# A change to a kernel

A Trainium2 kernel in raw Bass. Each change is traced through the code before it is run; then its result is given, and at the end why.

## The inputs

The reference program's inputs, by name, type and shape:

~~~text
x: float32 [12500, 128]
src: int32 [412500]
dst: int32 [412500]
edge_attr_64: float32 [412500, 64]
edge_weight: float32 [412500]
L0_gnn_W_msg_w: float32 [128, 192]
L0_gnn_W_msg_b: float32 [128]
L0_gnn_W_msg2_w: float32 [128, 128]
L0_gnn_W_msg2_b: float32 [128]
L0_gnn_W_apply_w: float32 [128, 256]
L0_gnn_W_apply_b: float32 [128]
L1_gnn_W_self: float32 [128, 128]
L1_gnn_b_self: float32 [128]
L1_gnn_W_nb: float32 [128, 128]
L1_gnn_b_nb: float32 [128]
L1_gnn_gamma: float32 [128]
L1_gnn_beta: float32 [128]
~~~

## The kernel

This version passes the check below. Parts that the changes do not touch are left out, as marked.

~~~python
import concourse.bass as bass
from concourse import mybir
from contextlib import ExitStack
F32 = mybir.dt.float32
BF16 = mybir.dt.bfloat16
I32 = mybir.dt.int32
ALU = mybir.AluOpType
ACT = mybir.ActivationFunctionType
AX = mybir.AxisListType
ds = bass.ds
P = 128
N = 12500
E = 412500
DE = 64
G = 4
T = -(-E // (P * G)) * G
EP = T * P
NG = T // G
NBODY = NG // 8
NPOOL = -(-NG // 8)
NPAIR = -(-NPOOL // 2)
NTF, NREST = divmod(N, P)
NBATCH = -(-(N + P) // (P * G))
NT = NBATCH * G
NP = NT * P
LEN = EP // P
PARTS = 8
FINAL = [min(T, (E - N + (c + 1) * G * P - 1) // P + 1) for c in range(NBATCH)]
X1_AT = -(-FINAL[0] // G) + 3
LAST_BODIES = X1_AT // 8
BIG = 3.4028234e38
LN_EPS = 1e-5
NORM_EPS = 1e-9
FILLS = -(-T // 512)
WS = ["wn", "wa1", "w2", "wa2", "wself", "wnb"]
BS = ["b_msg", "b2", "b_apply", "b_self", "b_nb", "gamma", "beta"]
def gnn(nc, x, edge_t, src_ring, dst_halo, dst_tiles, tile_base, weight_flat, mats, we, rows, out):
    p_table = nc.dram_tensor("p_table", (NP, P), F32, kind="Internal").ap()
    h_table = nc.dram_tensor("h_table", (NP, P), F32, kind="Internal").ap()
    ht_rows = nc.dram_tensor("ht_rows", (NBATCH * P, G * P), F32, kind="Internal").ap()
    self_rows = nc.dram_tensor("self_rows", (NP, P), F32, kind="Internal").ap()
    coef_flat = [nc.dram_tensor(n, (EP,), F32, kind="Internal").ap() for n in ("inv_flat", "alpha_flat")]
    with ExitStack() as ctx:
        def sb(name, shape, dt=F32):
            return ctx.enter_context(nc.sbuf_tensor(name, shape, dt))
        def sem(name):
            return ctx.enter_context(nc.semaphore(name))
        acc = sb("acc", [P, NP])
        xq = sb("xq", [P, NT, P])
        work = sb("work", [P, (10 * G + T // P + 1) * P])
        dloc = sb("dloc", [P, T])
        coef = sb("coef", [P, T])
        base = sb("base", [1, T], I32)
        rows_ring = sb("rows_ring", [P, 8 * G, P])
        idx = sb("idx", [P, 2, 16 * G], I32)
        onehot = sb("onehot", [P, 2, G * P])
        wmat = sb("wmat", [P, len(WS), P])
        we_sb = sb("we_sb", [2 * DE, P])
        brow = sb("brow", [P, len(BS), P])
        ident = sb("ident", [P, P])
        iota = sb("iota", [P, P])
        ones_b = sb("ones_b", [P, P], BF16)
        bias3 = sb("bias3", [P, 4, P], BF16)
        onec = sb("onec", [P, 1])
        zeroc = sb("zeroc", [P, 1])
        eps = sb("eps", [P, 1])
        unit_eps = sb("unit_eps", [P, 1])
        stat6 = sb("stat6", [P, NT, 6])
        mean = sb("mean", [P, NT])
        var = sb("var", [P, NT])
        sc_a = sb("sc_a", [P, NT])
# ... lines 72 to 77 left out
        def bias_rows(n):
            return bias3[:, bias_at[n]:bias_at[n] + 1, :].to_broadcast([P, G, P])
        def over4(n):
            return brow[:, BS.index(n):BS.index(n) + 1, :].to_broadcast([P, G, P])
        def four(ap):
            return ap.rearrange("p (t f) -> p t f", f=P)
        def flat(ap):
            return ap.rearrange("p t f -> p (t f)")
        def tiles(ap):
            return [ap[:, t * P:(t + 1) * P] for t in range(G)]
        def batch(c):
            return ds(c * (G * P), G * P)
        def q_rows(c):
            return xq[:, ds(c * G, G), :]
        def q_tile(c, t):
            return flat(xq[:, ds(c * G + t, 1), :])
        def u_tile(c, t):
            return acc[:, ds(c * (G * P) + t * P, P)]
        def of_tile(arr, c, t):
            return arr[:, ds(c * G + t, 1)]
        def scan_arrays(room):
            halo = room[:, 0:LEN + 2].bitcast(I32)
            eq = room[:, 3 * LEN + 2:3 * LEN + 2 + (LEN + 2) // 2].bitcast(BF16)[:, 0:LEN + 1]
            return halo, room[:, 0:LEN], room[:, LEN + 2:2 * LEN + 2], room[:, 2 * LEN + 2:3 * LEN + 2], eq
# ... lines 102 to 115 left out
        banks = [ctx.enter_context(nc.psum_tensor(f"bank{i}", [P, G * P], F32)) for i in range(8)]
# ... lines 117 to 121 left out
        names = """weights_loaded counts_in_loaded soft_in_loaded tile_arrays_loaded pad_zeroed constants_made
# ... lines 123 to 126 left out
            scalars_staged scalars_turned coef_filled sums_zeroed0 dloc_ready x_reloaded
            counts_made m1t_in_psum m1t_ready m2_in_psum m2_ready onehot0_ready sums0_in_psum sums0_added
            ht_loaded pre_in_psum pre_added x1_in_psum x1_added var1_ready root1_ready scale1_ready h2_ready sums_zeroed1
            h2_turned h2t_ready self_in_psum self_ready
# ... lines 131 to 133 left out
        S = {n: sem(n) for n in names}
# ... lines 135 to 137 left out
        s_x = [sem(f"x_loaded_{n}") for n in range(-(-NBATCH // 3))]
        s_rows = [[sem(f"rows{layer}_gathered_{k}") for k in range(8)] for layer in range(2)]
        s_idx = [S2["idx0_loaded"], S2["idx1_loaded"]]
        block = ctx.enter_context(nc.Block())
        def later(c, lag=1):
            return not isinstance(c, int) or c >= lag
        def each(eng, count, body):
            body(0)
            with eng.Fori(1, count) as c:
                body(c)
        def rounds(eng, body, slots, lag=0):
            for c in range(slots):
                body(c, c, 0)
            with eng.Fori(1, NBATCH // slots) as i:
                for h in range(slots):
                    body(slots * i + h, h, i)
            for c in range(NBATCH // slots * slots, NBATCH + lag):
                body(c, c % slots, c // slots)
        def pairs(eng, body, lag=0):
            rounds(eng, body, 2, lag)
        def used(slots, h):
            return (NBATCH - 1 - h) // slots + 1
        def has(c, lag=0):
            return not isinstance(c, int) or 0 <= c - lag < NBATCH
        def before(c, h, i):
            return c - 1, 1 - h, (i if h else i - 1)
        def bodies(eng, body, between=(), beside=None):
            between = dict(between)
            body(0)
            at = 1
            for stop in [*sorted(between), PRE]:
                for i in range(at, stop):
                    body(i)
                at = stop
                if stop in between:
                    between[stop]()
            beside = beside or body
            for i in range(PRE, PRE + NBATCH):
                beside(i)
            for i in range(PRE + NBATCH, NPOOL + 1):
                body(i)
        def closing(i, k, step):
            if isinstance(i, int) and i >= LAST_BODIES:
                step(8 * i + k - X1_AT)
        def live(i, k, lag):
            return not isinstance(i, int) or 0 <= 8 * i + k - lag < NG
        class Order:
            def __init__(self, eng, s):
                self.eng, self.s, self.start, self.n = eng, s, 0, 0
            def mark(self, ins):
                self.n += 1
                ins.then_inc(self.s, 1)
                return self.start + self.n
            def after(self, value):
                self.eng.wait_ge(self.s, value)
            def link(self, ins):
                self.n += 1
                ins.then_inc(self.s, 1)
                self.eng.wait_ge(self.s, self.start + self.n)
            def rounds(self, body, slots):
                start = self.start + self.n
                def counted(c, h, i):
                    self.start, self.n = start + c, 0
                    body(c, h, i)
                    assert self.n == 1
                rounds(self.eng, counted, slots)
                self.start, self.n = start + NBATCH, 0
        CHUNKS1 = [*(range(c, c + 2) for c in range(0, 20, 2)), *(range(c, c + 1) for c in range(20, NBATCH))]
        def columns(arr, chunk):
            return arr[:, chunk[0] * G:(chunk[-1] + 1) * G]
        STRIDE = 4
        at_step = [1 + STRIDE * (n + 1) for n in range(11)]
        PRE = at_step[-1] + 6
        PARTS0 = [range(c, min(c + 3, NBATCH)) for c in range(0, NBATCH, 3)]
        @block.sync
        def _(sp):
            def tiled(table, t0, t1):
                return table[t0 * P:t1 * P, :].rearrange("(t p) f -> p t f", p=P)
            def table_rows(table, c):
                return table[ds(c * (G * P), G * P), :].rearrange("(t p) f -> p t f", p=P)
            def load_x(n):
                t0, t1 = PARTS0[n][0] * G, min((PARTS0[n][-1] + 1) * G, NTF)
                sp.dma_start(xq[:, t0:t1, :], tiled(x, t0, t1)).then_inc(s_x[n], 16)
            load_x(0)
            sp.dma_start(brow[:, :, :].rearrange("p k f -> p (k f)"), rows.partition_broadcast(P)).then_inc(S["rows_loaded"], 16)
# ... lines 223 to 234 left out
            def store_p(c, h, i):
                if has(c):
                    sp.wait_ge(S["ht0_ready"], c + 1)
                    sp.dma_start(ht_rows[ds(c * P, P), :], ht0[h]).then_inc(S2["ht_stored"][h], 16)
                if has(c, 1):
                    c, h, i = before(c, h, i)
                    sp.wait_ge(S["p_ready"], c + 1)
                    sp.dma_start(table_rows(p_table, c), four(p_out[h])).then_inc(S2["p_stored"][h], 16)
            pairs(sp, store_p, lag=1)
            def store_scalars(n):
                sp.wait_ge(S["scalars_ready"], 2 * PARTS) if n else sp.wait_ge(S["counts_made"], 1)
                tot = (cnt_arrays, soft_arrays)[n][3]
                sp.dma_start(coef_flat[n].rearrange("(p l) -> p l", p=P), tot).then_inc(S["scalars_stored"], 16)
            def stage_scalars(n):
                whole = T // P
                sp.wait_ge(S["scalars_stored"], 16 * n + 16)
                sp.dma_start(stage[:, 0:whole, :], coef_flat[n][0:whole * P * P].rearrange("(b t e) -> t b e", t=P, e=P)).then_inc(S["scalars_staged"], 16)
                sp.dma_start(stage[0:T - whole * P, whole, :], coef_flat[n][whole * P * P:EP].rearrange("(t e) -> t e", e=P)).then_inc(S["scalars_staged"], 16)
            def load_idx(layer, pair):
                h = (pair + layer) % 2
                sp.dma_start(idx[:, h, :], src_ring[pair, :, :]).then_inc(s_idx[layer][h], 16)
            def loads0(i):
                edges0(i, i - PRE if isinstance(i, int) and 0 <= i - PRE < NBATCH else None)
            def load_pre(c):
                if later(c):
                    sp.wait_ge(S["pre_added"], c)
                sp.dma_start(ht_in, ht_rows[ds(c * P, P), :]).then_inc(S["ht_loaded"], 16)
                if not isinstance(c, int) or c < NBATCH - 1:
                    sp.dma_start(xq[:, ds(c * G, G), :], table_rows(x, c)).then_inc(S["x_reloaded"], 16)
                else:
                    sp.dma_start(xq[:, NTF - 1, :], x[(NTF - 1) * P:NTF * P, :]).then_inc(S["x_reloaded"], 16)
                    sp.dma_start(xq[0:NREST, NTF, :], x[NTF * P:N, :]).then_inc(S["x_reloaded"], 16)
            def edges0(i, beside=None):
                for chunk in range(4 * i, min(4 * i + 4, -(-NG // 2))):
                    if chunk >= 4:
                        sp.wait_ge(S["m1t_in_psum"], 2 * chunk - 6)
                    sp.dma_start(ef_ring[chunk % 4], edge_t[chunk, :, :]).then_inc(S2["edges_loaded"][chunk % 4], 16)
                if i >= 2 and i % 2 == 0 and i // 2 + 1 < NPAIR:
                    sp.wait_ge(S["m1t_in_psum"], 8 * i)
                    load_idx(0, i // 2 + 1)
                if beside is not None:
                    load_pre(beside)
            def load_soft():
                sp.wait_ge(S["coef_filled"], FILLS)
                sp.dma_start(soft_arrays[0], dst_halo).then_inc(S["soft_in_loaded"], 16)
                sp.dma_start(wgt, weight_flat.rearrange("(p l) -> p l", p=P)).then_inc(S["soft_in_loaded"], 16)
# ... lines 281 to 286 left out
            def reuse_x():
                sp.wait_ge(S["pad_zeroed"], 2)
                stage_scalars(1)
                loads0(PRE)
            for stop, what in ((2, load_soft), (at_step[-1] + 1, lambda: store_scalars(1)), (PRE, reuse_x)):
                for i in range(at, stop):
                    loads0(i)
# ... lines 294 to 303 left out
            def next_idx(i):
                if i >= 2 and i % 2 == 0 and i // 2 + 1 < NPAIR:
                    sp.wait_ge(S["sums1_in_psum"], 8 * i)
                    load_idx(1, i // 2 + 1)
            def beside1(c, h, i):
                if has(c):
                    if later(c, 2):
                        sp.wait_ge(S["h2_turned"], c - 1)
                    sp.dma_start(four(h2_in[h]), table_rows(h_table, c)).then_inc(S2["h2_loaded"][h], 16)
                if has(c, 2):
                    sp.wait_ge(S["self_ready"], c - 1)
                    sp.dma_start(table_rows(self_rows, c - 2), four(self_out[h])).then_inc(S2["self_stored"][h], 16)
                next_idx(c)
# ... lines 317 to 321 left out
            def load_self(c):
                if c >= 4:
                    sp.wait_ge(S["u_ready"], c - 3)
                sp.dma_start(four(self_in[c % 4]), table_rows(self_rows, c)).then_inc(S2["self_loaded"][c % 4], 16)
            def store_out(c):
                sp.wait_ge(S["fin_ready"], c + 1)
                done = S2["out_stored"][c % 4]
                if (c + 1) * G > NTF:
                    for t in range(c * G, NTF):
                        sp.dma_start(out[t * P:(t + 1) * P, :], four(fin[c % 4])[:, t - c * G, :]).then_inc(done, 16)
                    sp.dma_start(out[NTF * P:N, :], four(fin[c % 4])[0:NREST, NTF - c * G, :]).then_inc(done, 16)
                else:
                    sp.dma_start(table_rows(out, c), four(fin[c % 4])).then_inc(done, 16)
            for c in range(4):
                load_self(c)
            for i in range(NBATCH + 2, NPOOL):
                next_idx(i)
            ahead = 14
# ... lines 340 to 349 left out
        def _(pool):
# ... lines 351 to 362 left out
            def gather(layer, table, i):
# ... lines 364 to 368 left out
                for h in range(2):
                    for k in range(4):
                        if later(i):
                            pool.wait_ge(used, 8 * i + 4 * h + k - 7)
                        if h + k == 0 or later(i):
                            pool.sem_inc(S["pool_turns"], 1)
                        if not live(i, 4 * h + k, 0):
                            break
                        for j in range(G):
# ... lines 378 to 396 left out
        def _(act):
            act.wait_ge(S["constants_made"], 7)
            def root0(n):
                act.wait_ge(S["var0_ready"], n + 1)
                act.activation(columns(sc_a, PARTS0[n]), columns(var, PARTS0[n]), ACT.Sqrt, bias=eps[:, :], scale=1.0 / P).then_inc(S["root0_ready"], 1)
# ... lines 402 to 413 left out
                        act.wait_ge(S["p_in_psum"], c1 - 1)
                        act.wait_ge(S2["ht_stored"][h1], 16 * (c1 // 2))
                    act.activation(ht0[h1], ps_z[h1][:, :], ACT.Relu).then_inc(S["ht0_ready"], 1)
                if 0 <= c - 2 < NBATCH:
                    c2 = c - 2
                    act.wait_ge(S["p_in_psum"], c2 + 1)
                    if c2 >= 2:
                        act.wait_ge(S2["p_stored"][h], 16 * (c2 // 2))
                    act.activation(p_out[h], ps_m1t[h][:, :], ACT.Copy).then_inc(S["p_ready"], 1)
            root0(0)
            for n, part in enumerate(PARTS0):
                if n + 1 < len(PARTS0):
                    root0(n + 1)
                for c in part:
                    table_p(c)
            table_p(NBATCH)
            table_p(NBATCH + 1)
            def fill(n):
                for q in range(FILLS):
                    act.wait_ge(S["scalars_turned"], n * FILLS + q + 1)
                    width = min(512, T - 512 * q)
                    act.activation(coef[:, 512 * q:512 * q + width], ps_m1t[q % 2][:, 0:width], ACT.Copy).then_inc(S["coef_filled"], 1)
            def clear(a, z):
                act.activation(acc[:, a:z], zeroc[:, :].to_broadcast([P, z - a]), ACT.Copy).then_inc(S["sums_zeroed0"], 1)
            act.wait_ge(S["limits0_made"], 1)
            clear(0, LEN + 2)
            act.wait_ge(S["counts_made"], 1)
            clear(LEN + 2, 2 * LEN + 2)
            clear(3 * LEN + 2, NP)
            act.wait_ge(S["dloc_ready"], 1)
            act.wait_ge(S["scalars_stored"], 16)
            clear(2 * LEN + 2, 3 * LEN + 2)
            fill(0)
            def layer0(i):
                for k in range(8):
                    if live(i, k, 0):
                        g, slot = 8 * i + k, k % 2
                        act.wait_ge(S["m1t_in_psum"], g + 1)
                        if later(g, 2):
                            act.wait_ge(S["m2_in_psum"], g - 1)
                        act.activation(m1t_sb[slot], ps_m1t[slot][:, :], ACT.Relu).then_inc(S["m1t_ready"], 1)
                    if live(i, k, 1):
                        g, slot = 8 * i + k - 1, (k + 1) % 2
                        act.wait_ge(S["m2_in_psum"], g + 1)
                        if later(g, 2):
                            act.wait_ge(S["sums0_in_psum"], g - 1)
                        act.activation(m2_sb[slot], ps_m2[slot][:, :], ACT.Relu).then_inc(S["m2_ready"], 1)
                    closing(i, k, x1_step)
            def x1_step(s):
                for n, chunk in enumerate(CHUNKS1):
                    if chunk[-1] == s - 3:
                        act.wait_ge(S["var1_ready"], n + 1)
                        act.activation(columns(sc_a, chunk), columns(var, chunk), ACT.Sqrt, bias=eps[:, :], scale=1.0 / P).then_inc(S["root1_ready"], 1)
                c = s - 6
                if 0 <= c < NBATCH:
                    h, n = c % 2, [c in chunk for chunk in CHUNKS1].index(True)
                    act.wait_ge(S["scale1_ready"], n + 1)
                    if c >= 2:
                        act.wait_ge(S2["h2_stored"][h], 16 * (c // 2))
                    for t in range(G):
                        at = c * G + t
                        ins = act.activation(four(h2_out[h])[:, t, :], xq[:, at, :], ACT.Relu, bias=mean[:, at:at + 1], scale=sc_a[:, at:at + 1])
                    ins.then_inc(S["h2_ready"], 1)
                    act.wait_ge(S["h2_ready"], c + 1)
                    act.dma_start(h_table[c * G * P:(c + 1) * G * P, :].rearrange("(t p) f -> p t f", p=P), four(h2_out[h])).then_inc(S2["h2_stored"][h], 16)
            def exponentials():
                act.wait_ge(S["less_max_ready"], PARTS)
                act.activation(wgt, wgt, ACT.Exp).then_inc(S["exp_ready"], 1)
            bodies(act, layer0, {at_step[4]: exponentials})
            for s in range(8 * (NPOOL + 1) - X1_AT, NBATCH + 6):
                x1_step(s)
            fill(1)
            def self_part(c, h, i):
                act.wait_ge(S["h2_turned"], c + 1)
                if later(c, 2):
                    act.wait_ge(S["self_in_psum"], c - 1)
                act.activation(h2t[h], ps_m1t[h][:, :], ACT.Copy).then_inc(S["h2t_ready"], 1)
                act.wait_ge(S["self_in_psum"], c + 1)
                if later(c, 2):
                    act.wait_ge(S2["self_stored"][h], 16 * i)
                act.activation(self_out[h], ps_m2[h][:, :], ACT.Copy).then_inc(S["self_ready"], 1)
            for c in range(NBATCH):
                self_part(c, c % 2, c // 2)
            def four_of(arr, c):
                return arr[:, c * G:(c + 1) * G]
            order = Order(act, S["scalar_order"])
            def tail_step(s):
                c = s
                if 0 <= c < NBATCH:
                    act.wait_ge(S["sums1_added"], FINAL[c])
                    if c >= 2:
                        act.wait_ge(S["norms_in_psum"], c - 1)
                    act.activation(squares[c % 2], acc[:, c * G * P:(c + 1) * G * P], ACT.Square).then_inc(S["squares_ready"], 1)
                c = s - 1
                if 0 <= c < NBATCH:
                    act.wait_ge(S["norms_in_psum"], c + 1)
                    act.activation(four_of(sc_a, c), four_of(ps_norm, c), ACT.Sqrt).then_inc(S["norm_root_ready"], 1)
                c = s - 5
                if 0 <= c < NBATCH:
                    act.wait_ge(S["unit_arg_ready"], c + 1)
                    order.link(act.activation(four_of(sc_b, c), four_of(sc_b, c), ACT.Sqrt))
                    act.activation(four_of(sc_b, c), four_of(sc_b, c), ACT.Square, bias=unit_eps[:, :]).then_inc(S["unit_root_ready"], 1)
                c = s - 7
                if 0 <= c < NBATCH:
                    act.wait_ge(S["var2_ready"], c + 1)
                    act.activation(four_of(sc_b, c), four_of(sc_b, c), ACT.Sqrt, scale=1.0 / P).then_inc(S["root2_ready"], 1)
                c = s - 9
                if 0 <= c < NBATCH:
                    act.wait_ge(S["scale2_ready"], c + 1)
                    for at in range(c * G, c * G + G):
                        tile = acc[:, at * P:(at + 1) * P]
                        ins = act.activation(tile, tile, ACT.Identity, bias=mean[:, at:at + 1], scale=sc_b[:, at:at + 1])
                    ins.then_inc(S["rows2_ready"], 1)
            for s in range(NBATCH + 9):
                tail_step(s)
        @block.vector
        def _(dve):
            order = Order(dve, S["vector_order"])
            link = order.link
            def row_stats(src, c):
                dve.sem_inc(S["vector_turns"], 1)
                for t in range(G):
                    ins = dve.bn_stats(flat(stat6[:, ds(c * G + t, 1), :]), src(c, t))
                return ins
            def mean_and_var():
                me, se, mo, so = (stat6[:, :, n] for n in (1, 2, 4, 5))
                link(dve.tensor_tensor(mean[:, :], me, mo, ALU.subtract))
                link(dve.tensor_tensor(mean[:, :], mean[:, :], mean[:, :], ALU.mult))
                link(dve.scalar_tensor_tensor(var[:, :], mean[:, :], P / 4.0, se, ALU.mult, ALU.add))
                link(dve.tensor_tensor(var[:, :], var[:, :], so, ALU.add))
                link(dve.tensor_scalar(var[:, :], var[:, :], 1.0 / P, None, ALU.mult))
                link(dve.tensor_tensor(mean[:, :], me, mo, ALU.add))
                link(dve.tensor_scalar(mean[:, :], mean[:, :], 0.5, None, ALU.mult))
            def normalise(dst, src, c, scale):
                for t in range(G):
                    ins = dve.tensor_scalar(dst(t), src(c, t), of_tile(mean, c, t), of_tile(scale, c, t), ALU.subtract, ALU.mult)
                return ins
# ... lines 551 to 553 left out
            def cuts(n):
                return [(i * LEN // n, (i + 1) * LEN // n) for i in range(n)]
            def scan(dst, mask, data, op0, op1, initial, back, n):
                way = slice(None, None, -1) if back else slice(None)
                for a, z in cuts(n)[way]:
                    link(dve.tensor_tensor_scan(dst[:, a:z][:, way], mask[:, a:z][:, way], data[:, a:z][:, way], initial, op0, op1))
                    initial = dst[:, a:a + 1] if back else dst[:, z - 1:z]
# ... lines 561 to 583 left out
            def equalities(arrays, n):
                halo, _, _, _, eq = arrays
                for a, z in cuts(n):
                    z += z == LEN
                    link(dve.tensor_tensor(eq[:, a:z], halo[:, a + 1:z + 1], halo[:, a:z], ALU.is_equal))
            def forward(arrays, mask, data, op0, op1, initial, n):
                carried_scan(arrays[2], mask, data, op0, op1, initial, False, n)
            def back_over(arrays, n):
                _, _, fwd, tot, eq = arrays
                same_after = eq[:, 1:LEN + 1]
                for a, z in cuts(n):
                    link(dve.scalar_tensor_tensor(fwd[:, a:z], same_after[:, a:z], 0.0, fwd[:, a:z], ALU.is_equal, ALU.mult))
                carried_scan(tot, same_after, fwd, ALU.mult, ALU.add, 0.0, True, n)
            def raw_stats(n, chunk):
                me, se, mo, so = (stat6[:, chunk[0] * G:(chunk[-1] + 1) * G, j] for j in (1, 2, 4, 5))
                mu, v = columns(mean, chunk), columns(var, chunk)
                link(dve.tensor_tensor(mu, me, mo, ALU.subtract))
                link(dve.scalar_tensor_tensor(v, mu, P / 4.0, mu, ALU.mult, ALU.mult))
                link(dve.tensor_tensor(v, v, se, ALU.add))
                return mu, v, me, mo, so
            def shift_and_scale(chunk):
                r, mu = columns(sc_a, chunk), columns(mean, chunk)
                link(dve.reciprocal(r, r))
                return dve.scalar_tensor_tensor(mu, mu, -0.5, r, ALU.mult, ALU.mult)
# ... lines 608 to 619 left out
            def stats0(n):
                dve.wait_ge(s_x[n], 16 if n < len(PARTS0) - 1 else 32)
                for c in PARTS0[n]:
                    for at in range(c * G, c * G + G):
                        ins = dve.bn_stats(stat6[:, at, :], xq[:, at, :])
                link(ins)
                mu, v, me, mo, so = raw_stats(n, PARTS0[n])
                link(dve.tensor_tensor(mu, me, mo, ALU.add))
                dve.tensor_tensor(v, v, so, ALU.add).then_inc(S["var0_ready"], 1)
            def norm0(n):
                dve.wait_ge(S["root0_ready"], n + 1)
                link(shift_and_scale(PARTS0[n]))
                dve.sem_inc(S["scale0_ready"], 1)
                for c in PARTS0[n]:
                    if c >= 2:
                        dve.wait_ge(S["normed0_turned"], c - 1)
                    for t in range(G - 1):
                        at = c * G + t
                        ins = dve.tensor_scalar(normed0[c % 2][:, t, :], xq[:, at, :], sc_a[:, at:at + 1], mean[:, at:at + 1], ALU.mult, ALU.add)
                    ins.then_inc(S["normed0_ready"], 1)
# ... lines 640 to 658 left out
            def limits():
                dve.wait_ge(S["soft_in_loaded"], 32)
                equalities(soft_arrays, PARTS)
                for a, z in cuts(PARTS):
                    link(dve.tensor_scalar(lim[:, a:z], same_before[:, a:z], 2.0, -1.0, ALU.mult, ALU.add))
                    link(dve.tensor_scalar(lim[:, a:z], lim[:, a:z], BIG, None, ALU.mult))
            def less_max():
                for a, z in cuts(PARTS):
                    dve.tensor_tensor(wgt[:, a:z], wgt[:, a:z], tot[:, a:z], ALU.subtract).then_inc(S["less_max_ready"], 1)
            def forward_sums():
                dve.wait_ge(S["exp_ready"], 1)
                forward(soft_arrays, same_before, wgt, ALU.mult, ALU.add, 0.0, PARTS)
            def invert(n):
                for a, z in cuts(2 * PARTS)[n * PARTS // 2:(n + 1) * PARTS // 2]:
                    link(dve.reciprocal(tot[:, a:z], tot[:, a:z]))
                    dve.tensor_tensor(tot[:, a:z], tot[:, a:z], wgt[:, a:z], ALU.mult).then_inc(S["scalars_ready"], 1)
            def clear_last_tiles():
                dve.wait_ge(S["scalars_stored"], 32)
                dve.memset(xq[:, NTF:NT, :], 0.0).then_inc(S["pad_zeroed"], 1)
            steps = [limits,
                     lambda: forward(soft_arrays, lim, wgt, ALU.min, ALU.max, -BIG, PARTS),
                     lambda: back_over(soft_arrays, PARTS),
                     less_max,
                     lambda: None,
                     forward_sums,
                     lambda: back_over(soft_arrays, PARTS),
                     lambda: invert(0), lambda: invert(1), lambda: invert(2), lambda: invert(3)]
            def bases(group):
                _, at = nc.values_load_multi_w_load_instructions(
                    base[0:1, ds(G * group, G)], engines=[mybir.EngineType.DVE], min_val=0, max_val=N,
                    skip_runtime_bounds_check_because="destinations are nodes or N")
                return at
            def sums_and_onehots(layer, i, k, lag_sum, lag_hot, in_psum, added, hot):
                slots = (2, 4)[layer]
                adds, hots = live(i, k, lag_sum), live(i, k, lag_hot)
                gs, gh = 8 * i + k - lag_sum, 8 * i + k - lag_hot
                if adds:
                    at = bases(gs)
                    dve.wait_ge(in_psum, gs + 1)
                for j in range(G):
                    if adds:
                        if later(gs * G + j):
                            dve.wait_ge(added, gs * G + j)
                        win = acc[:, ds(at[j], P)]
                        dve.tensor_tensor(win, win, ps_sum[layer][k % slots][:, j * P:(j + 1) * P], ALU.add).then_inc(added, 1)
                    if hots:
                        t = gh * G + j
                        ins = dve.tensor_scalar(hot_slots[layer][k % slots][:, j * P:(j + 1) * P], iota[:, :], dloc[:, ds(t, 1)], coef[:, ds(t, 1)],
                                                ALU.is_equal, ALU.mult)
                if hots:
                    ins.then_inc(hot, 1)
            def x1_sum(c):
                dve.wait_ge(S["x1_in_psum"], c + 1)
                rows4 = xq[:, c * G:c * G + G, :]
                dve.tensor_tensor(rows4, rows4, four(ps_z[c % 2][:, :]), ALU.add).then_inc(S["x1_added"], 1)
            def x1_scale(n, chunk):
                dve.wait_ge(S["root1_ready"], n + 1)
                shift_and_scale(chunk).then_inc(S["scale1_ready"], 1)
            def x1_step(s):
                s -= 1
                if 0 <= s < NBATCH:
                    x1_sum(s)
                for n, chunk in enumerate(CHUNKS1):
                    if chunk[-1] == s - 3:
                        x1_scale(n, chunk)
                if 0 <= s - 1 < NBATCH:
                    dve.wait_ge(S["x1_added"], s)
                    for t in range(G):
                        at = (s - 1) * G + t
                        ins = dve.bn_stats(stat6[:, at, :], xq[:, at, :])
                    for n, chunk in enumerate(CHUNKS1):
                        if chunk[-1] == s - 1:
                            link(ins)
                            mu, v, me, mo, so = raw_stats(n, chunk)
                            link(dve.tensor_tensor(mu, me, mo, ALU.add))
                            dve.tensor_tensor(v, v, so, ALU.add).then_inc(S["var1_ready"], 1)
            def layer0(i):
                for k in range(8):
                    sums_and_onehots(0, i, k, 2, 0, S["sums0_in_psum"], S["sums0_added"], S["onehot0_ready"])
                    closing(i, k, x1_step)
            def layer0_and_pre(i):
                c = i - PRE
                layer0(i)
                dve.wait_ge(S["pre_in_psum"], c + 1)
                dve.wait_ge(S["x_reloaded"], 16 * c + (32 if isinstance(c, int) and c == NBATCH - 1 else 16))
                dve.tensor_tensor(q_rows(c), q_rows(c), four(ps_z[0][:, :]), ALU.add).then_inc(S["pre_added"], 1)
            dve.wait_ge(S["coef_filled"], FILLS)
            dve.wait_ge(S["sums_zeroed0"], 4)
            inverse_cuts = [0, *range(128, T, 194)]
            inverse = Order(dve, S["inverse_order"])
            def invert_counts(n):
                a, z = inverse_cuts[n], (*inverse_cuts[1:], T)[n]
                inverse.link(dve.reciprocal(coef[:, a:z], coef[:, a:z]))
            between = {n: lambda n=n: invert_counts(n) for n in range(1, len(inverse_cuts))}
            for at, step in [*zip(at_step, steps), (at_step[-1] + 3, clear_last_tiles)]:
                between[at] = (lambda step=step, n=at: (invert_counts(n), step())) if at in between else step
            invert_counts(0)
            bodies(dve, layer0, between, beside=layer0_and_pre)
            def four_of(arr, c):
                return arr[:, c * G:(c + 1) * G]
            marks = {}
            def tail_step(s):
                def batch_at(lag):
                    return s - lag if 0 <= s - lag < NBATCH else None
                inv, raw, arg, scl, gam, fin_c = (batch_at(lag) for lag in (2, 4, 6, 8, 10, 11))
                parts_of = {c: [stat6[:, c * G:(c + 1) * G, j] for j in range(6)] for c in (raw, inv) if c is not None}
                if inv is not None:
                    root = four_of(sc_a, inv)
                    dve.wait_ge(S["norm_root_ready"], inv + 1)
                    marks["inv"] = order.mark(dve.tensor_scalar(root, root, NORM_EPS, None, ALU.add))
                if fin_c is not None:
                    c = fin_c
                    dve.wait_ge(S["scaled_ready"], c + 1)
                    if c >= 4:
                        dve.wait_ge(S2["out_stored"][c % 4], 16 * (c // 4))
                    dve.tensor_tensor(four(fin[c % 4]), four(acc[:, c * G * P:(c + 1) * G * P]), xq[:, c * G:(c + 1) * G, :], ALU.add).then_inc(S["fin_ready"], 1)
                if inv is not None:
                    order.after(marks["inv"])
                    marks["inv"] = order.mark(dve.reciprocal(root, root))
                if raw is not None:
                    diff, me, se, both_parts, mo, so = parts_of[raw]
                    mu, v, r2 = four_of(mean, raw), four_of(var, raw), four_of(sc_b, raw)
                    order.after(marks["stats", raw])
                    marks["diff"] = order.mark(dve.tensor_tensor(diff, me, mo, ALU.subtract))
                    marks["parts"] = order.mark(dve.tensor_tensor(both_parts, se, so, ALU.add))
                    marks["mu"] = order.mark(dve.tensor_tensor(mu, me, mo, ALU.add))
                if gam is not None:
                    dve.wait_ge(S["rows2_ready"], gam + 1)
                    rows4 = four(acc[:, gam * G * P:(gam + 1) * G * P])
                    dve.tensor_tensor(rows4, rows4, over4("gamma"), ALU.mult).then_inc(S["scaled_ready"], 1)
                if raw is not None:
                    order.after(marks["mu"])
                    marks["v"] = order.mark(dve.scalar_tensor_tensor(v, diff, P / 4.0, diff, ALU.mult, ALU.mult))
                    marks["r2"] = order.mark(dve.scalar_tensor_tensor(r2, mu, P / 4.0, mu, ALU.mult, ALU.mult))
                if inv is not None:
                    c = inv
                    order.after(marks["inv"])
                    dve.wait_ge(S["nb_in_psum"], c + 1)
                    dve.wait_ge(S2["self_loaded"][c % 4], 16 * (c // 4) + 16)
                    for t in range(G):
                        at = c * G + t
                        ins = dve.scalar_tensor_tensor(acc[:, at * P:(at + 1) * P], ps_nb[c % 3][:, t * P:(t + 1) * P], sc_a[:, at:at + 1],
                                                       four(self_in[c % 4])[:, t, :], ALU.mult, ALU.add)
                    ins.then_inc(S["u_ready"], 1)
                if raw is not None:
                    order.after(marks["r2"])
                    marks["v"] = order.mark(dve.tensor_tensor(v, v, both_parts, ALU.add))
                stats = batch_at(3)
                if stats is not None:
                    dve.wait_ge(S["u_ready"], stats + 1)
                    for at in range(stats * G, stats * G + G):
                        ins = dve.bn_stats(stat6[:, at, :], acc[:, at * P:(at + 1) * P])
                    marks["stats", stats] = order.mark(ins)
                if raw is not None:
                    order.after(marks["v"])
                    dve.tensor_tensor(r2, r2, v, ALU.add).then_inc(S["unit_arg_ready"], 1)
                if scl is not None:
                    scale, mu_s = four_of(sc_b, scl), four_of(mean, scl)
                    dve.wait_ge(S["root2_ready"], scl + 1)
                    marks["scale"] = order.mark(dve.reciprocal(scale, scale))
                if arg is not None:
                    root, v_a = four_of(sc_b, arg), four_of(var, arg)
                    dve.wait_ge(S["unit_root_ready"], arg + 1)
                    dve.scalar_tensor_tensor(root, root, LN_EPS * P, v_a, ALU.mult, ALU.add).then_inc(S["var2_ready"], 1)
                if scl is not None:
                    order.after(marks["scale"])
                    dve.scalar_tensor_tensor(mu_s, mu_s, -0.5, scale, ALU.mult, ALU.mult).then_inc(S["scale2_ready"], 1)
            def layer1(i):
                for k in range(8):
                    sums_and_onehots(1, i, k, 4, 0, S["sums1_in_psum"], S["sums1_added"], S["onehot1_ready"])
                    closing(i, k, lambda s: tail_step(s - 4))
            dve.wait_ge(S["coef_filled"], 2 * FILLS)
            dve.wait_ge(S["sums_zeroed1"], NBATCH)
            dve.sem_inc(S["vector_turns"], 1)
            def beside1(i):
                layer1(i)
                dve.tensor_tensor(q_rows(i), q_rows(i), over4("beta"), ALU.add)
            for i in range(NBATCH):
                beside1(i)
            for i in range(NBATCH, NPOOL + 1):
                layer1(i)
            for s in range(8 * (NPOOL + 1) - X1_AT - 4, NBATCH + 11):
                tail_step(s)
        @block.tensor
        def _(pe):
            def turn(dst, src):
                for d, s in zip(tiles(dst), src):
                    ins = pe.transpose(d, s, ident[:, :])
                return ins
            def products(dst, pairs_of, bias=None):
                if bias is not None:
                    pe.matmul(four(dst), ones_b[:, :], bias_rows(bias), start=True, stop=False)
                for t in range(G):
                    for n, (left, right) in enumerate(pairs_of):
                        ins = pe.matmul(tiles(dst)[t], left[t], right[t] if isinstance(right, list) else right,
                                        start=bias is None and n == 0,
                                        stop=n == len(pairs_of) - 1 and (bias is None or t == G - 1))
                return ins
            def carry(n, back):
                pe.wait_ge(S["ends_ready"], n)
                pe.matmul(ps_z[0][0:1, 0:P], keep[:, 2:3], ident[:, :], start=True, stop=True)
                pe.matmul(ps_z[0][0:1, P:2 * P], keep[:, back:back + 1], ident[:, :], start=True, stop=True).then_inc(S["ends_turned"], 1)
                pe.wait_ge(S["carry_ready"], n)
                at = (3 if back else 2) * P
                pe.matmul(ps_z[1][:, 0:1], rowk[0:1, at:at + P], onec[0:1, 0:1], start=True, stop=True).then_inc(S["carry_turned"], 1)
                pe.wait_ge(S["ends_read"], n)
                pe.wait_ge(S["carry_read"], n)
            pe.wait_ge(S["constants_made"], 7)
            pe.wait_ge(S["weights_loaded"], 48)
            pe.wait_ge(S["bias_ready"], 1)
            def table_p(c, h, i):
                if has(c):
                    pe.wait_ge(S["normed0_ready"], c + 1)
                    pe.wait_ge(S["fourth0_ready"], c + 1)
                    if later(c, 2):
                        pe.wait_ge(S["ht0_ready"], c - 1)
                    turn(ps_z[h][:, :], [normed0[h][:, t, :] for t in range(G)]).then_inc(S["normed0_turned"], 1)
                if has(c, 1):
                    c, h, i = before(c, h, i)
                    pe.wait_ge(S["ht0_ready"], c + 1)
                    if later(c, 2):
                        pe.wait_ge(S["p_ready"], c - 1)
                    products(ps_m1t[h][:, :], [(tiles(ht0[h]), w["wn"])], "b_msg").then_inc(S["p_in_psum"], 1)
            pairs(pe, table_p, lag=1)
            def fill(n):
                pe.wait_ge(S["scalars_staged"], 32 * n + 32)
                for q in range(FILLS):
                    if n * FILLS + q > 1:
                        pe.wait_ge(S["coef_filled"], n * FILLS + q - 1)
                    for j in range(4 * q, min(4 * q + 4, T // P + 1)):
                        h = min(P, T - j * P)
                        ins = pe.transpose(ps_m1t[q % 2][:, (j % 4) * P:(j % 4) * P + h], stage[0:h, j, :], ident[0:h, 0:h])
                    ins.then_inc(S["scalars_turned"], 1)
            carry(1, 0)
            carry(2, 1)
            fill(0)
            pe.wait_ge(S["coef_filled"], FILLS)
            def layer0(i):
                for k in range(8):
                    if live(i, k, 0):
                        g, slot = 8 * i + k, k % 2
                        pe.wait_ge(s_rows[0][k], 64 * i + 64)
                        if later(g, 2):
                            pe.wait_ge(S["m1t_ready"], g - 1)
                        for j in range(G):
                            pe.matmul(tiles(ps_m1t[slot])[j], rows_ring[:, G * k + j, :], ident[:, :], start=j == 0, stop=False, is_transpose=True)
                        chunk, rows_of = k // 2, slice(DE * (k // 4), DE * (k // 4) + DE)
                        pe.wait_ge(S2["edges_loaded"][chunk], 16 * i + 16)
                        pe.matmul(ps_m1t[slot][:, :], we_sb[rows_of, :], ef_ring[chunk][:, slot * 512:slot * 512 + 512], start=False, stop=True).then_inc(S["m1t_in_psum"], 1)
                    if live(i, k, 1):
                        g, slot = 8 * i + k - 1, (k + 1) % 2
                        pe.wait_ge(S["m1t_ready"], g + 1)
                        if later(g, 2):
                            pe.wait_ge(S["m2_ready"], g - 1)
                        products(ps_m2[slot][:, :], [(tiles(m1t_sb[slot]), w["w2"])], "b2").then_inc(S["m2_in_psum"], 1)
                    if live(i, k, 2):
                        g, slot = 8 * i + k - 2, k % 2
                        pe.wait_ge(S["m2_ready"], g + 1)
                        pe.wait_ge(S["onehot0_ready"], g + 1)
                        if later(g, 2):
                            pe.wait_ge(S["sums0_added"], 4 * g - 4)
                        products(ps_agg[slot][:, :], [(tiles(m2_sb[slot]), tiles(onehot[:, slot, :]))]).then_inc(S["sums0_in_psum"], 1)
                    closing(i, k, x1_product)
            def x1_product(c):
                if 0 <= c < NBATCH:
                    pe.wait_ge(S["sums0_added"], FINAL[c])
                    if c == 0:
                        pe.wait_ge(S["pre_added"], NBATCH)
                    if c >= 2:
                        pe.wait_ge(S["x1_added"], c - 1)
                    products(ps_z[c % 2][:, :], [(tiles(acc[:, c * G * P:(c + 1) * G * P]), w["wa2"])]).then_inc(S["x1_in_psum"], 1)
            def layer0_and_pre(i):
                c = i - PRE
                layer0(i)
                pe.wait_ge(S["ht_loaded"], 16 * c + 16)
                if later(c):
                    pe.wait_ge(S["pre_added"], c)
                products(ps_z[0][:, :], [(tiles(ht_in), w["wa1"])], "b_apply").then_inc(S["pre_in_psum"], 1)
            between = {}
            for n, (step, back) in enumerate(((1, 0), (2, 1), (5, 0), (6, 1))):
                between[at_step[step]] = lambda n=n, back=back: carry(3 + n, back)
            bodies(pe, layer0, between, beside=layer0_and_pre)
            fill(1)
            pe.wait_ge(S["coef_filled"], 2 * FILLS)
            def layer1(i):
                for k in range(8):
                    if live(i, k, 0):
                        g, slot = 8 * i + k, k % 4
                        pe.wait_ge(s_rows[1][k], 64 * i + 64)
                        pe.wait_ge(S["onehot1_ready"], g + 1)
                        if later(g, 4):
                            pe.wait_ge(S["sums1_added"], 4 * g - 12)
                        products(ps_sum[1][slot][:, :], [([rows_ring[:, G * k + j, :] for j in range(G)], tiles(hot_slots[1][slot]))]).then_inc(S["sums1_in_psum"], 1)
                    closing(i, k, neighbours)
            def neighbours(c):
                if 0 <= c < NBATCH:
                    pe.wait_ge(S["squares_ready"], c + 1)
                    if c >= 1:
                        pe.wait_ge(S["norm_root_ready"], c)
                    for t in range(G):
                        at = c * G + t
                        ins = pe.matmul(ps_norm[:, at:at + 1], squares[c % 2][:, t * P:(t + 1) * P], onec[:, :], start=True, stop=True)
                    ins.then_inc(S["norms_in_psum"], 1)
                    if c >= 3:
                        pe.wait_ge(S["u_ready"], c - 2)
                    products(ps_nb[c % 3][:, :], [(tiles(acc[:, c * G * P:(c + 1) * G * P]), w["wnb"])]).then_inc(S["nb_in_psum"], 1)
            def beside1(c, h, i):
                pe.wait_ge(S2["h2_loaded"][h], 16 * i + 16)
                if later(c, 2):
                    pe.wait_ge(S["h2t_ready"], c - 1)
                turn(ps_m1t[h][:, :], tiles(h2_in[h])).then_inc(S["h2_turned"], 1)
                layer1(c)
                pe.wait_ge(S["h2t_ready"], c + 1)
                if later(c, 2):
                    pe.wait_ge(S["self_ready"], c - 1)
                products(ps_m2[h][:, :], [(tiles(h2t[h]), w["wself"])], "b_sn").then_inc(S["self_in_psum"], 1)
            for c in range(NBATCH):
                beside1(c, c % 2, c // 2)
            for i in range(NBATCH, NPOOL + 1):
                layer1(i)
_ARGS = ["x", "edge_t", "src_ring", "dst_halo", "dst_tiles", "tile_base", "weight_flat", "mats", "we", "rows"]
def kernel(x, src, dst, edge_attr_64, edge_weight, L0_gnn_W_msg_w, L0_gnn_W_msg_b, L0_gnn_W_msg2_w, L0_gnn_W_msg2_b,
           L0_gnn_W_apply_w, L0_gnn_W_apply_b, L1_gnn_W_self, L1_gnn_b_self, L1_gnn_W_nb, L1_gnn_b_nb, L1_gnn_gamma,
           L1_gnn_beta):
    import numpy as np
    import concourse.bacc as bacc
    from concourse.bass_utils import run_bass_kernel_spmd as run
    c = np.ascontiguousarray
    pad = EP - E
    dst_pad = np.pad(np.asarray(dst), (0, pad), constant_values=N)
    src_pad = np.pad(np.asarray(src), (0, pad))
    ends = np.pad(dst_pad, 1, constant_values=-1)
    edges = np.pad(np.asarray(edge_attr_64), ((0, pad), (0, 0)))
    wm, wa = np.asarray(L0_gnn_W_msg_w), np.asarray(L0_gnn_W_apply_w)
    arrays = {
# ... lines 994 to 1007 left out
    ins = [nc.dram_tensor(f"in_{n}", arrays[n].shape, mybir.dt.from_np(arrays[n].dtype), kind="ExternalInput").ap() for n in _ARGS]
    out = nc.dram_tensor("rows_out", (N, P), F32, kind="ExternalOutput").ap()
# ... lines 1010 to 1013 left out
~~~

## The check

Each version is built for the chip and then run in the instruction-level simulator with its race detector on. The run must end, and the outputs must be finite and agree with the reference within bounds. A version can fail by a data race, a semaphore race, a deadlock, NaN or inf, wrong values, a read of memory that it has not written, or a refusal by the build. The simulator fills memory that was never written with NaN and refuses most reads of bytes that still belong to an earlier tile. The race detector takes semaphore waits and drains, with what follows from them, as order. Queue order serves between TensorE's matmuls and transposes, except in the row-tile case below; on another engine it does not order a compute instruction's write after an earlier compute instruction's read, whatever the distance. It also counts as data races, when nothing orders them, two engines on one PSUM bank and 32-partition quadrant, reads included; two matmuls from different row tiles of one tiling mode into one bank and quadrant; and two Pool instructions in which different Q7 cores both read or both write the same 16 partitions, the cores being counted from each operand's start partition. A wait on an engine's compute instruction covers its earlier compute instructions. Most reads of SBUF or PSUM bytes last written under another tensor's name are refused, padding included.

## Change 1, to the kernel above

~~~diff
--- before.py
+++ after.py
@@ -27,6 +27,7 @@
 PARTS = 8
 FINAL = [min(T, (E - N + (c + 1) * G * P - 1) // P + 1) for c in range(NBATCH)]
 X1_AT = -(-FINAL[0] // G) + 3
+X0_AT = X1_AT + 2
 LAST_BODIES = X1_AT // 8
 BIG = 3.4028234e38
 LN_EPS = 1e-5
@@ -176,9 +177,9 @@
                 beside(i)
             for i in range(PRE + NBATCH, NPOOL + 1):
                 body(i)
-        def closing(i, k, step):
-            if isinstance(i, int) and i >= LAST_BODIES:
-                step(8 * i + k - X1_AT)
+        def closing(i, k, step, at):
+            if i >= LAST_BODIES:
+                step(8 * i + k - at)
         def live(i, k, lag):
             return not isinstance(i, int) or 0 <= 8 * i + k - lag < NG
         class Order:
@@ -452,13 +453,13 @@
                         if later(g, 2):
                             act.wait_ge(S["m2_in_psum"], g - 1)
                         act.activation(m1t_sb[slot], ps_m1t[slot][:, :], ACT.Relu).then_inc(S["m1t_ready"], 1)
-                    if live(i, k, 1):
-                        g, slot = 8 * i + k - 1, (k + 1) % 2
+                    if live(i, k, 2):
+                        g, slot = 8 * i + k - 2, k % 2
                         act.wait_ge(S["m2_in_psum"], g + 1)
                         if later(g, 2):
                             act.wait_ge(S["sums0_in_psum"], g - 1)
                         act.activation(m2_sb[slot], ps_m2[slot][:, :], ACT.Relu).then_inc(S["m2_ready"], 1)
-                    closing(i, k, x1_step)
+                    closing(i, k, x1_step, X0_AT)
             def x1_step(s):
                 for n, chunk in enumerate(CHUNKS1):
                     if chunk[-1] == s - 3:
@@ -480,7 +481,7 @@
                 act.wait_ge(S["less_max_ready"], PARTS)
                 act.activation(wgt, wgt, ACT.Exp).then_inc(S["exp_ready"], 1)
             bodies(act, layer0, {at_step[4]: exponentials})
-            for s in range(8 * (NPOOL + 1) - X1_AT, NBATCH + 6):
+            for s in range(8 * (NPOOL + 1) - X0_AT, NBATCH + 6):
                 x1_step(s)
             fill(1)
             def self_part(c, h, i):
@@ -734,8 +735,8 @@
                             dve.tensor_tensor(v, v, so, ALU.add).then_inc(S["var1_ready"], 1)
             def layer0(i):
                 for k in range(8):
-                    sums_and_onehots(0, i, k, 2, 0, S["sums0_in_psum"], S["sums0_added"], S["onehot0_ready"])
-                    closing(i, k, x1_step)
+                    sums_and_onehots(0, i, k, 4, 2, S["sums0_in_psum"], S["sums0_added"], S["onehot0_ready"])
+                    closing(i, k, x1_step, X0_AT)
             def layer0_and_pre(i):
                 c = i - PRE
                 layer0(i)
@@ -826,7 +827,7 @@
             def layer1(i):
                 for k in range(8):
                     sums_and_onehots(1, i, k, 4, 0, S["sums1_in_psum"], S["sums1_added"], S["onehot1_ready"])
-                    closing(i, k, lambda s: tail_step(s - 4))
+                    closing(i, k, lambda s: tail_step(s - 4), X1_AT)
             dve.wait_ge(S["coef_filled"], 2 * FILLS)
             dve.wait_ge(S["sums_zeroed1"], NBATCH)
             dve.sem_inc(S["vector_turns"], 1)
@@ -905,20 +906,20 @@
                         chunk, rows_of = k // 2, slice(DE * (k // 4), DE * (k // 4) + DE)
                         pe.wait_ge(S2["edges_loaded"][chunk], 16 * i + 16)
                         pe.matmul(ps_m1t[slot][:, :], we_sb[rows_of, :], ef_ring[chunk][:, slot * 512:slot * 512 + 512], start=False, stop=True).then_inc(S["m1t_in_psum"], 1)
-                    if live(i, k, 1):
-                        g, slot = 8 * i + k - 1, (k + 1) % 2
+                    if live(i, k, 2):
+                        g, slot = 8 * i + k - 2, k % 2
                         pe.wait_ge(S["m1t_ready"], g + 1)
                         if later(g, 2):
                             pe.wait_ge(S["m2_ready"], g - 1)
                         products(ps_m2[slot][:, :], [(tiles(m1t_sb[slot]), w["w2"])], "b2").then_inc(S["m2_in_psum"], 1)
-                    if live(i, k, 2):
-                        g, slot = 8 * i + k - 2, k % 2
+                    if live(i, k, 4):
+                        g, slot = 8 * i + k - 4, k % 2
                         pe.wait_ge(S["m2_ready"], g + 1)
                         pe.wait_ge(S["onehot0_ready"], g + 1)
                         if later(g, 2):
                             pe.wait_ge(S["sums0_added"], 4 * g - 4)
                         products(ps_agg[slot][:, :], [(tiles(m2_sb[slot]), tiles(onehot[:, slot, :]))]).then_inc(S["sums0_in_psum"], 1)
-                    closing(i, k, x1_product)
+                    closing(i, k, x1_product, X0_AT)
             def x1_product(c):
                 if 0 <= c < NBATCH:
                     pe.wait_ge(S["sums0_added"], FINAL[c])
@@ -949,7 +950,7 @@
                         if later(g, 4):
                             pe.wait_ge(S["sums1_added"], 4 * g - 12)
                         products(ps_sum[1][slot][:, :], [([rows_ring[:, G * k + j, :] for j in range(G)], tiles(hot_slots[1][slot]))]).then_inc(S["sums1_in_psum"], 1)
-                    closing(i, k, neighbours)
+                    closing(i, k, neighbours, X1_AT)
             def neighbours(c):
                 if 0 <= c < NBATCH:
                     pe.wait_ge(S["squares_ready"], c + 1)
~~~

### Trace

1. The hunks in order.
- Constants: new `X0_AT = X1_AT + 2`.
- `closing`: takes `at`, and loses its `isinstance(i, int)` test.
- ACT `layer0`: the `m2_sb` Relu goes from lag 1 to lag 2 (reads `ps_m2`; semaphores `m2_in_psum`, `sums0_in_psum`, `m2_ready`). Its closing uses `X0_AT`.
- ACT leftover loop: now starts at `8 * (NPOOL + 1) - X0_AT`.
- DVE `layer0`: sums go from lag 2 to 4, one-hots from 0 to 2 (`ps_sum[0]`, `onehot`, `acc`). Closing uses `X0_AT`.
- DVE `layer1`: passes `X1_AT`.
- PE `layer0`: the `ps_m2` product goes from lag 1 to 2, the `ps_agg` product from 2 to 4. Closing uses `X0_AT`.
- PE `layer1`: passes `X1_AT`.

2. Constants by hand. 412500/512 is 805.7, so T = 806*4 = 3224, NG = 806 and NPOOL = 101. 12628/512 is 24.7, so NBATCH = 25. `FINAL[0]` = 400511//128 + 1 = 3129. ceil(3129/4) = 783, so X1_AT = 786, X0_AT = 788 and LAST_BODIES = 98.

3. Does `closing` ever get a symbolic `i`, now that `i >= LAST_BODIES` is bare? `bodies` uses `for i in range(...)` in every part, `layer1` is called from Python ranges, and no `Fori` encloses either. Every `i` is an int, so the removed test changes nothing.

4. Slots under the new lags. `(k + 1) % 2` at lag 1 became `k % 2` at lag 2. The group is 8i+k-2, with the parity of k, so `m1t_sb[slot]` and `ps_m2[slot]` match the m1t stage's group parity. At lag 4 the parity is also k. DVE uses `k % slots` with slots = 2 for gs = t-4 and gh = t-2, which both match.

5. Do the engines block each other in the new pipeline? Take step t = 100.
- PE m1t(100) waits `m1t_ready` 99, which is the Relu of group 98 in ACT step 98.
- PE m2(98) waits `m1t_ready` 99 and `m2_ready` 97 (Relu of group 96, ACT step 98).
- PE sums(96) waits `m2_ready` 97, `onehot0_ready` 97 (DVE step 98) and `sums0_added` 380. That count covers groups 0..94, and DVE step 98 adds group 94.
- ACT step 100: the Relu of m1t(100) waits `m2_in_psum` 99, from PE's step 100 product. The Relu of m2(98) waits `m2_in_psum` 99 and `sums0_in_psum` 97, both from PE step 100.
- DVE step 100 adds group 96, which needs `sums0_in_psum` 97.

Every PE wait listed here reaches back two steps and every ACT or DVE wait listed looks to the same PE step, so there is no cycle among them.

6. Is a one-hot slot overwritten while it is read? DVE step 100 writes group 98 over group 96's slot. It first ran `dve.wait_ge(in_psum, gs + 1)` with gs = 96, so that product is complete. At t = 2 and 3 only one-hots 0 and 1 are written, into unused slots. For `m1t_sb`, Relu(100) overwrites group 98, whose reader is covered by `m2_in_psum` 99. For `m2_sb`, Relu m2(98) overwrites group 96 after `sums0_in_psum` 97. In PSUM, `m2_ready` guards `ps_m2`, and `sums0_added` of 4g-4 guards `ps_agg`. All five are ordered.

7. Do the bodies run long enough for the lagged stages? The last body is i = 101, so steps run 0..815. Group 805 at lag 4 falls on step 809. Covered.

8. x1 on PE: `x1_product(c)` is called at step 788+c. The last, c = 24, is at 812, within 815. It waits `FINAL[0]` = 3129 at c = 0, which is the first add of group 782, done in DVE step 786. The middle case c = 12 waits 3177, the first add of group 794, DVE step 798, against PE step 800. `x1_in_psum` reaches 25.

9. x1 on ACT: the in-body steps reach s = 815-788 = 27. The leftover loop runs `range(816 - 788, 31)`, that is s = 28, 29, 30. Batch 24 has s = 30, so it is reached, with no step skipped or repeated.

10. x1 on DVE: does it reach its last step too? The in-body argument is at most 815-788 = 27, and `x1_step` begins with `s -= 1`, so the inner s is at most 26.
- `x1_sum(24)` needs inner 24: reached.
- Stats of batch 24 need `s - 1` = 24, inner 25: reached, and the 15th `var1_ready` is given.
- `x1_scale` for the last chunk needs `chunk[-1] == s - 3`, so 24 = s-3, inner 27, argument 28, step 816: beyond 815.

After `bodies(dve, layer0, between, beside=layer0_and_pre)` comes `def four_of`, with no leftover loop for `x1_step` and no omitted lines between. With the old offset 786 the argument reached 29 and the call fell on step 814. The shift by two therefore loses exactly this call.

11. Consequence. CHUNKS1 has 10 pairs and 5 singles, 15 chunks, and the last is range(24, 25). `shift_and_scale(chunk).then_inc(S["scale1_ready"], 1)` runs for n = 0..13 only; chunk 13 ends at 23, inner s 26, step 815, the very last. `scale1_ready` stops at 14. ACT at s = 30 takes c = 24, n = 14, and executes `act.wait_ge(S["scale1_ready"], n + 1)`, asking for 15. No other printed line increments that semaphore, so ACT never passes.

12. Can something else release or preempt this? ACT's root for chunk 14 is at s = 27 and waits `var1_ready` 15, which is met, so ACT does arrive at s = 30. Its `fill(1)` follows the stuck wait. DVE then sits at `dve.wait_ge(S["coef_filled"], 2 * FILLS)`, and PE reaches its second `coef_filled` inside or after `fill(1)`. Neither passes without ACT. DVE does not return to `x1_scale`.

13. Neighbouring interplay, briefly. `layer0_and_pre` runs in bodies 51..75 and x1 from body 98, so `ps_z` use does not overlap. The `carry` calls come between whole bodies on both PE and DVE. The m1t stage keeps lag 0, so the sp edge-ring waits on `m1t_in_psum` hold the same meaning. The gather's unprinted lines are unchanged. `layer1` retains 786: `tail_step` there is followed by a leftover loop starting at 816 - 786 - 4 = 26, which continues the in-body maximum of 25.

14. Weighing. The lag changes are consistent and ordered. The missing fifteenth `x1_scale` is certain on every schedule and is met before layer 1 begins, and the printed code shows no race or bad read before it. The forecast is a hang: ACT waits for `scale1_ready` 15 while DVE and PE wait for `coef_filled`.

Verdict before the run: it deadlocks (chance of passing: 3 in 100).

### Result

The version deadlocked.

~~~text
DeadlockException: Deadlock detected!
simulate(): machine quiescent with 40 timeline(s) still parked — deadlock:
  core 0 I-111689: parked on SemWait { wait: SyncWait { sync_type: semaphore, id: 135, ant_name: Some("coef_filled"), wait_mode: sem_ge_imm, wait_value: Some(8), wait_reg: None }, receive_overhead_ns: 29 }
~~~

## Trying a fix

Steps 10 and 11 found it. The parked wait, `coef_filled` at 8, is PE's `fill(1)` at q = 2 (7 + 2 - 1, `FILLS` = 7). ACT cannot fill because `scale1_ready` stays at 14. DVE must make the call with argument 28 after its bodies.

~~~diff
--- before.py
+++ after.py
@@ -756,4 +756,6 @@
             invert_counts(0)
             bodies(dve, layer0, between, beside=layer0_and_pre)
+            for s in range(8 * (NPOOL + 1) - X0_AT, NBATCH + 4):
+                x1_step(s)
             def four_of(arr, c):
                 return arr[:, c * G:(c + 1) * G]
~~~

The new loop makes one call, argument 28: inner s is 27, so only `x1_scale(14, range(24, 25))` runs. Its `root1_ready` 15 comes from ACT at s = 27, inside the bodies. Then `scale1_ready` reaches 15 and ACT can go on to `fill(1)`. The added links keep program order, and no other stage is repeated. The remaining risk is a fault in layer 1 or in left-out lines that the hang hid. Chance of passing: 93 in 100.

The patched version passed the check.

The pass confirms that the fifteenth `x1_scale` was all that the check lacked; the patched version was not run on a chip. The patch cures the fault and keeps every new lag and the `X0_AT` offset. The one added call gives up nothing of the change. Testing `chunk[-1] == s - 2` for `x1_scale` on the vector engine would also bring that call inside the bodies, with a step less of slack; that is untested.

## Why change 1 failed

The deciding rule comes from the code: a wait above the total of all increments never ends. Before the change, the offset 786 let the vector engine's step argument reach 29 inside the bodies, so every chunk got its scale without a leftover loop on that engine. A chip would hang as well (not run).

The trace in hindsight. The forecast was right, and for the real cause. Step 10 decided it, by carrying the last argument through `s -= 1`; steps 11 and 12 followed it to the count and to the blocked `fill(1)`. The message settles where one waiter stands, which step 12 had left as "inside or after": TensorE is inside `fill(1)`. The pass of the patched version supports steps 5 and 6 in the simulator: the new lags of 2 and 4 are sound there. Step 11 checked only the printed lines for other increments of `scale1_ready`; that no left-out line supplies the fifteenth is borne out by the deadlock and by the patch, which adds just that call.

To carry over. When a pipeline's start offset is moved later inside loops of fixed length, recompute for each engine the last step argument, including any inner shift such as `s -= 1`, and check that every call that others wait for is still made, for instance by a leftover loop on that engine for what falls beyond the end.
